# A change to a kernel

A Trainium2 kernel in Tile. Each change is traced through the code before it is run; then its result is given, and at the end why.

## The inputs

From the reference program:

~~~python
kernel_name = 'mk_metaformer_d4_conv_nhwc96_8481a1'
~~~

The reference program's inputs, by name, type and shape:

~~~text
x: float32 [4, 64, 64, 96]
L0_conv_ln_gamma: float32 [96]
L0_conv_ln_beta: float32 [96]
L0_conv_W_in: float32 [96, 4896]
L0_conv_b_in: float32 [4896]
L0_conv_W_out: float32 [96, 96]
L0_conv_b_out: float32 [96]
L0_ffn_W1: float32 [384, 96]
L0_ffn_b1: float32 [384]
L0_ffn_W2: float32 [96, 384]
L0_ffn_b2: float32 [96]
L1_conv_in_proj_w: float32 [384, 96]
L1_conv_conv_w: float32 [192, 1, 3, 3]
L1_conv_conv_b: float32 [192]
L1_conv_x_proj_weight: float32 [4, 38, 192]
L1_conv_dt_projs_weight: float32 [4, 192, 6]
L1_conv_dt_projs_bias: float32 [4, 192]
L1_conv_A_logs: float32 [768, 16]
L1_conv_Ds: float32 [768]
L1_conv_out_norm_w: float32 [192]
L1_conv_out_norm_b: float32 [192]
L1_conv_out_proj_w: float32 [96, 192]
L1_ffn_W1: float32 [384, 96]
L1_ffn_b1: float32 [384]
L1_ffn_W2: float32 [96, 384]
L1_ffn_b2: float32 [96]
L2_conv_in_proj_w: float32 [384, 96]
L2_conv_conv_w: float32 [192, 1, 3, 3]
L2_conv_conv_b: float32 [192]
L2_conv_x_proj_weight: float32 [4, 38, 192]
L2_conv_dt_projs_weight: float32 [4, 192, 6]
L2_conv_dt_projs_bias: float32 [4, 192]
L2_conv_A_logs: float32 [768, 16]
L2_conv_Ds: float32 [768]
L2_conv_out_norm_w: float32 [192]
L2_conv_out_norm_b: float32 [192]
L2_conv_out_proj_w: float32 [96, 192]
L2_ffn_W1: float32 [384, 96]
L2_ffn_b1: float32 [384]
L2_ffn_W2: float32 [96, 384]
L2_ffn_b2: float32 [96]
L3_conv_in_proj_w: float32 [384, 96]
L3_conv_conv_w: float32 [192, 1, 3, 3]
L3_conv_conv_b: float32 [192]
L3_conv_x_proj_w: float32 [4, 38, 192]
L3_conv_dt_w: float32 [4, 192, 6]
L3_conv_dt_b: float32 [4, 192]
L3_conv_A_logs: float32 [768, 16]
L3_conv_Ds: float32 [768]
L3_conv_ln_g: float32 [192]
L3_conv_ln_b: float32 [192]
L3_conv_out_proj_w: float32 [96, 192]
L3_ffn_W1: float32 [384, 96]
L3_ffn_b1: float32 [384]
L3_ffn_W2: float32 [96, 384]
L3_ffn_b2: float32 [96]
~~~

## The kernel

This version passes the check below. Parts that the changes do not touch are left out, as marked.

~~~python
from contextlib import ExitStack
import numpy as np
import concourse.bass as bass
import concourse.tile as tile
from concourse import mybir
from concourse._compat import with_exitstack
from concourse.masks import make_identity
F32 = mybir.dt.float32
F16 = mybir.dt.float16
BF16 = mybir.dt.bfloat16
F8 = mybir.dt.float8e5
AF = mybir.ActivationFunctionType
ALU = mybir.AluOpType
NB = 4
HW = 64
L = HW * HW
C = 96
NS = 16
DI = 192
R = 6
HID = 4 * C
T = 1024
MM = 512
G = MM // 128
NSTRIP = L // MM
SR = MM // HW
NSEG = L // T
PAD = HW + 2
CHUNKS = (((0, 0), (64, 1)), ((64, 0), (0, 1)), ((128, 0), (128, 1)))
NB3 = 96
NC2 = 2 * NS
XPW = NB3 + 2 * R
W_IN = 0
W_OUT = W_IN + 6 * 128
W_CW = W_OUT + 2 * C
W_CB = W_CW + 9 + 6
W_DTB = W_CB + 2
W_AL = W_DTB + 6
W_DS = W_AL + 6 * NS
W_LN = W_DS + 6
W_XP = W_LN + 4
W_SSM = W_XP + 6 * XPW
LG, LQ = C // 32, NS // 4
LT = LG * LQ
L0_GATE = 2 * C
L0_OUT = L0_GATE + C
L0_BIAS = L0_OUT + C
L0_BO = L0_BIAS + 3 * LT + 2 + 3
L0_N = L0_BO + C
F_W2 = HID
F_B1 = F_W2 + 3 * C
F_B2 = F_B1 + 3
F_N = F_B2 + C
class InOrder:
    def __init__(self, tc, engine):
        self.tc, self.engine, self.last = tc, engine, None
    def __getattr__(self, name):
        f = getattr(self.engine, name)
        def call(*a, **k):
            ins = f(*a, **k).ins
            if self.last is not None:
                self.tc.add_manual_dep(
                    ins,
                    self.last,
                    mybir.DependencyInfo(mybir.DependencyClass.NoSync, mybir.DependencyReason.DATA),
                    reason="in order",
                )
            self.last = ins.name
        return call
class Chain:
    def __init__(self, gen, need=False):
        self.gen, self.need, self.done = gen, need, False
@with_exitstack
def metaformer(ctx: ExitStack, tc: tile.TileContext, x, l0_ab, l0_rest, ssm, ffn, out):
    nc = tc.nc
    pe, act, dve, pool, sp = (
        InOrder(tc, e) for e in (nc.tensor, nc.scalar, nc.vector, nc.gpsimd, nc.sync)
    )
    pools = {
        n: ctx.enter_context(tc.tile_pool(name=f"sb{n}", bufs=n)) for n in (1, 2, 3, 4, 5, 6, 13)
    }
    dram = ctx.enter_context(tc.tile_pool(name="dram", bufs=6, space=bass.MemoryType.DRAM))
    pbc = ctx.enter_context(tc.tile_pool(name="pbc", bufs=2, space=bass.MemoryType.PSUM))
    def sb(bufs, tag, shape, dtype=F32):
        return pools[bufs].tile(shape, dtype, tag=tag, name=tag)
    def const(name, shape, dtype=F32):
        return pools[1].tile(shape, dtype, name=name)
    wides = []
    def wide():
        return wides[0].tile([128, T], F32, tag="bc", name="bc")
    banks = {"free": 2, "back": 0, "pool": pbc}
    def bank(name):
        banks["free"] -= 1
        return banks["pool"].tile([128, MM], F32, tag="ps", name=name)
    def release():
        banks["back"] += 1
    def settle():
        banks["free"] += banks["back"]
        banks["back"] = 0
    def exp_and_ln():
        act.preload_act_table_set("natural_log_exp_and_others")
    def pump(chain):
        if chain is None or chain.done:
            return False
        if callable(chain.need):
            if not chain.need():
                return False
        elif chain.need and banks["free"] < 1:
            return False
        try:
            chain.need = next(chain.gen)
        except StopIteration:
            chain.done = True
        return True
    def drain(chain, others=lambda: None, until=lambda: False):
        while chain is not None and not chain.done and not until():
            if not pump(chain):
                others()
            settle()
    exp_and_ln()
    ident = const("ident", [128, 128])
    make_identity(nc, ident)
    twice = const("twice", [128, 128])
# ... lines 124 to 127 left out
    stacked = twice[:, 0:64]
# ... lines 129 to 147 left out
    for layer in range(4):
# ... lines 149 to 159 left out
    class Norm:
        def __init__(self):
            t = sb(13, "norm", [128, 3, G])
            self.v, self.r, self.nm = (t[:, i, :] for i in range(3))
        def measure(self, src, width, e):
            st = sb(5, "st", [128, G, 6])
            mv = sb(5, "mv", [128, G, 2])
# ... lines 167 to 176 left out
        def settle(self):
            act.activation(self.r, self.r, AF.Exp, scale=-0.5)
            yield
            refine(self.r, self.v)
            pool.tensor_tensor(self.nm, self.nm, self.r, ALU.mult)
    def refine(r, v):
        t = sb(5, "t", [128, G])
        pool.tensor_tensor(t, r, r, ALU.mult)
        pool.tensor_tensor(t, t, v, ALU.mult)
        pool.tensor_scalar(t, t, -0.5, 1.5, ALU.mult, ALU.add)
        pool.tensor_tensor(r, r, t, ALU.mult)
    def normalise(dst, src, width, r, nm):
        for g in range(G):
            act.activation(
                dst[:, g, 0:width],
                src[:, g, 0:width],
                AF.Identity,
                bias=nm[:, g : g + 1],
                scale=r[:, g : g + 1],
            )
    def transpose_strip(ps, src, lo, hi):
        for g in range(G):
            pe.transpose(ps[0 : hi - lo, 128 * g : 128 * g + 128], src[:, g, lo:hi], ident)
    def tokens(d, s):
        return d[s * MM : (s + 1) * MM, :].rearrange("(g p) c -> p g c", p=128)
    class Weights:
        def __init__(self, layer):
            self.layer, self.xp = layer, None
            self.w = sb(2, "w", [128, W_XP])
            sp.dma_start(out=self.w, in_=ssm[layer - 1, :, 0:W_XP])
        def derive(self):
            w = self.w
            self.decay = sb(2, "decay", [128, 6 * NS])
            act.activation(self.decay, w[:, W_AL:W_DS], AF.Exp)
            dve.tensor_scalar(self.decay, self.decay, -1.0, None, ALU.mult)
            skip = sb(2, "skip", [128, 3])
            dve.tensor_tensor(skip, w[:, W_DS : W_DS + 3], w[:, W_DS + 3 : W_DS + 6], ALU.add)
            self.skip = sb(2, "skipd", [128, 3, 64])
            for c in range(3):
                dve.tensor_scalar(self.skip[:, c, :], stacked, skip[:, c : c + 1], None, ALU.mult)
        def load_xp(self):
            if self.xp is None:
                self.xp = sb(1, "xp", [128, 6 * XPW])
                sp.dma_start(out=self.xp, in_=ssm[self.layer - 1, :, W_XP:W_SSM])
        def derive_taps(self, some):
            if 0 in some:
                self.lo = sb(1, "tap_lo", [128, 9, 128])
                self.hi = sb(1, "tap_hi", [128, 6, 128])
            for t in some:
                src, dst = (ident, self.lo[:, t, :]) if t < 9 else (twice, self.hi[:, t - 9, :])
                act.activation(dst, src, AF.Copy, scale=self.w[:, W_CW + t : W_CW + t + 1])
    weights = {}
    class Image:
        pass
    def join_orders(im, s, hold):
        yr, yc = hold["in"].pop(s)
        if s + 1 < NSTRIP:
            load_y(im, s + 1, hold)
        cols_a, part_c = hold["cols"]
        yt = sb(2, "yt", [128, G, DI])
        def join(ps, g):
            t0, r0 = 128 * g, SR * s + 2 * g
            o, hi = ps[:, g % 2, 0:128], ps[:, g % 2, 128:DI]
            pe.matmul(o, yr[:, t0 : t0 + 128], ident, start=True, stop=False)
            for r in range(2):
                v = cols_a.rearrange("p (c r) -> p r c", r=HW)[:, r0 + r, :]
                pe.matmul(o[64 * r : 64 * r + 64], v, ident, start=False, stop=True)
            yield
            pe.matmul(hi, yc[:, t0 : t0 + 128], ident[0:64, 0:64], start=True, stop=False)
            for r in range(2):
                for k in range(2):
                    p = slice(64 * k, 64 * k + 64)
                    v = part_c.rearrange("p (c r) -> p r c", r=HW)[p, r0 + r, :]
                    q = 64 * r + 32 * k
                    pe.matmul(
                        hi[q : q + 32], v, ident[p, p], start=False, stop=True, tile_position=(64 * k, q)
                    )
        for pair in range(2):
            ps = bank("y_t")[:, 0 : 2 * DI].rearrange("p (g c) -> p g c", g=2)
            yield from join(ps, 2 * pair)
            yield
            yield from join(ps, 2 * pair + 1)
            yield
            act.copy(yt[:, 2 * pair : 2 * pair + 2, :], ps)
            release()
            yield pair == 0
        yield
# ... lines 264 to 266 left out
    def mixer_out(im, layer, s, hold):
        w = weights[layer].w
        yt, norm = hold.pop(("y", s))
        zl, zh, xr = load_z(im, s)
# ... lines 271 to 293 left out
        ps = bank("out_proj")
# ... lines 295 to 308 left out
    def load_x(im, s):
        xr = sb(2, "xr", [128, G, C])
        sp.dma_start(out=xr, in_=tokens(im.x, s))
        return xr
    def load_y(im, s, hold):
        t = slice(s * MM, (s + 1) * MM)
        yr, yc = sb(3, "pad0", [128, MM]), sb(3, "pad1", [64, MM])
        sp.dma_start(out=yc, in_=im.y[2, 0:64, t])
        sp.dma_start(out=yr[0:64], in_=im.y[0, 0:64, t])
        sp.dma_start(out=yr[64:128], in_=im.y[1, 0:64, t])
        hold["in"][s] = yr, yc
    def load_z(im, s):
        t = slice(s * MM, (s + 1) * MM)
        zl, zh = sb(2, "zl", [128, MM]), sb(2, "zh", [64, MM])
        sp.dma_start(out=zl, in_=im.z[0:128, t])
        sp.dma_start(out=zh, in_=im.z[128:DI, t])
        return zl, zh, load_x(im, s)
    def measure_x(im, s, hold):
        x1 = load_x(im, s)
        yield
        yield
        norm = Norm()
        yield from norm.measure(x1, C, 1e-5)
        hold["x", s] = x1, norm
    def feed_forward(im, layer, s, hold, dst):
        w1, w2, b = ffw[layer]
        x1, norm = hold.pop(("x", s))
# ... lines 336 to 341 left out
        ps = bank("ff_xt")
# ... lines 343 to 367 left out
        ps = bank("ff_y")
# ... lines 369 to 404 left out
        ps = bank("in_xt")
# ... lines 406 to 410 left out
    def project_in(im, layer, s, hold):
        w, xt = weights[layer].w, hold["xt"]
        pads = [sb(3, f"pad{i}", [128, SR + 2, PAD]) for i in range(2)]
        before = hold["pads"].get(s - 1)
        for i, p in enumerate(pads):
# ... lines 416 to 418 left out
            if s == 0:
                pool.memset(p[0:m, 0, :], 0.0)
            if s == NSTRIP - 1:
                pool.memset(p[0:m, SR + 1, :], 0.0)
        hold["pads"][s] = pads
        inner = slice(1, 1 + HW)
        for i, p in enumerate(pads):
            yield True
            ps = bank("in_proj")
            pe.matmul(ps, w[0:C, W_IN + 128 * i : W_IN + 128 * i + 128], xt, start=True, stop=True)
            yield
            v = ps.rearrange("p (h w) -> p h w", w=HW)
            m = 128 if i == 0 else 64
            act.copy(p[0:m, 1 : 1 + SR, inner], v[0:m])
            if i == 1:
                act.copy(p[64:128, 0:SR, inner], v[64:128])
            if before is not None:
                act.copy(before[i][0:m, SR + 1, inner], v[0:m, 0, :])
                act.copy(p[0:m, 0, inner], before[i][0:m, SR, inner])
            release()
        zs = []
        for i, m in ((0, 128), (1, 64)):
            yield True
            o = W_IN + 256 + 128 * i
            ps = bank("z")
            pe.matmul(ps[0:m], w[0:C, o : o + m], xt, start=True, stop=True)
            yield
            z = sb(2, "zl" if i == 0 else "zh", [m, MM])
            act.copy(z, ps[0:m])
            release()
            zs.append(z)
        hold["z"][s] = zs
    def take_in(im, layer, s, hold):
        yield from normalise_in(im, s, hold)
        yield
        yield from project_in(im, layer, s, hold)
    def gate_z(im, s, hold):
        if s < NSTRIP:
            for z in hold["z"][s]:
                act.activation(z, z, AF.Silu)
    def store_z(im, s, hold):
        if s < NSTRIP:
            t = slice(s * MM, (s + 1) * MM)
            for z, a in zip(hold["z"].pop(s), (0, 128)):
                sp.dma_start(out=im.z[a : a + z.shape[0], t], in_=z)
    def convolve(im, layer, s, hold):
        lo, hi = hold["pads"].pop(s)
        taps = weights[layer]
        w = taps.w
        raw = []
        groups = (
            [(taps.lo[:, t, :], lo[:, t // 3 : t // 3 + SR, t % 3 : t % 3 + HW]) for t in range(9)],
            [(taps.hi[:, t, :], hi[:, 0:SR, t : t + HW]) for t in range(3)]
            + [(taps.hi[0:64, 3 + t, :], hi[0:64, 2 : 2 + SR, t : t + HW]) for t in range(3)],
        )
        for i, group in enumerate(groups):
            ps = bank("conv")
            for at, (lhs, rhs) in enumerate(group):
                pe.matmul(ps, lhs, rhs, start=at == 0, stop=at == len(group) - 1)
                yield
            v = sb(1, f"u{i}", [128, MM])
            act.copy(v, ps)
            release()
            yield i == 0
            raw.append(v)
        for i, v in enumerate(raw):
            act.activation(v, v, AF.Silu, bias=w[:, W_CB + i : W_CB + i + 1])
        gate_z(im, s + 1, hold)
        exp_and_ln()
        yield
        yield
        store_z(im, s + 1, hold)
        t = slice(s * MM, (s + 1) * MM)
        cols_a, part_c = hold["cols"]
        sp.dma_start(out=im.u[0, 0:64, t], in_=raw[0][0:64])
        sp.dma_start(out=im.u[1, 0:64, t], in_=raw[0][64:128])
        sp.dma_start(out=im.u[2, 0:64, t], in_=raw[1][0:64])
        for p, src, dst, c0, nc_ in (
            (slice(0, 128), raw[0], cols_a, 0, HW),
            (slice(0, 64), raw[1], part_c, 0, HW // 2),
            (slice(64, 128), raw[1], part_c, HW // 2, HW // 2),
        ):
            pool.tensor_copy(
                dst[p].rearrange("p (c r) -> p r c", r=HW)[:, SR * s : SR * s + SR, :],
                src[p].rearrange("p (r c) -> p r c", c=HW)[:, :, c0 : c0 + nc_],
            )
            if p.start or p.stop == 128:
                yield
        if s == NSTRIP - 1:
            yield
            sp.dma_start(out=im.u[1, 64:128, :], in_=cols_a[0:64])
            sp.dma_start(out=im.u[0, 64:128, :], in_=cols_a[64:128])
            for k in range(2):
                sp.dma_start(
                    out=im.u[2, 64:128, k * L // 2 : (k + 1) * L // 2],
                    in_=part_c[64 * k : 64 * k + 64],
                )
    def between(im, layer, dst=None):
        hold = {"in": {}, "pads": {}, "z": {}}
        new = dram.tile([L, C], F32, tag="x", name="x") if dst is None else dst
        def columns():
            return sb(1, "cols_a", [128, L]), sb(1, "part_c", [128, L // 2])
        def first():
            if layer:
                cols_a, part_c = hold["cols"] = columns()
                sp.dma_start(out=cols_a[0:64], in_=im.y[1, 64:128, :])
                sp.dma_start(out=cols_a[64:128], in_=im.y[0, 64:128, :])
# ... lines 526 to 534 left out
        done = {"y": 0, "x": 0, "end": 0}
        def joins():
            for s in range(NSTRIP):
                yield lambda: done["x"] > s - 2
                yield True
                yield from join_orders(im, s, hold)
                done["y"] += 1
        def mixers():
            for s in range(NSTRIP):
                yield lambda: done["end"] > s - 2 and (layer == 0 or done["y"] > s)
                if layer:
                    yield from mixer_out(im, layer, s, hold)
                else:
                    yield from measure_x(im, s, hold)
                done["x"] += 1
        def feeds():
            for s in range(NSTRIP):
                yield lambda: done["x"] > s
                yield from feed_forward(im, layer, s, hold, new)
                done["end"] += 1
        yield [Chain(f()) for f in (feeds, mixers, joins)[: 3 if layer else 2]]
        if dst is not None:
            return
        def second():
            if layer + 1 not in weights:
                weights[layer + 1] = Weights(layer + 1)
                for _ in range(4):
                    yield
                weights[layer + 1].derive()
                for t in range(0, 15, 3):
                    yield
                    weights[layer + 1].derive_taps(range(t, t + 3))
            im.x = new
            im.u = dram.tile([3, 128, L], F32, tag="u", name="u")
            im.z = dram.tile([DI, L], F32, tag="z", name="z")
            hold["cols"] = columns()
            hold["in"][0] = load_x(im, 0)
            yield
            yield
        yield [Chain(second())]
        done = {"in": 0, "out": 0}
        def takes():
            for s in range(NSTRIP):
                yield lambda: done["out"] > s - 3
                yield from take_in(im, layer + 1, s, hold)
                done["in"] += 1
        def convolves():
            yield lambda: done["in"] > 0
            gate_z(im, 0, hold)
            exp_and_ln()
            yield
            yield
            store_z(im, 0, hold)
            for s in range(NSTRIP):
                yield lambda: done["in"] > min(s + 1, NSTRIP - 1)
                yield True
                yield from convolve(im, layer + 1, s, hold)
                done["out"] += 1
        yield [Chain(f()) for f in (convolves, takes)]
    class Job:
        def __init__(self, rounds, rate=1.4):
            self.rounds, self.rate, self.credit = rounds, rate, 0.0
            self.chains, self.done = [], False
        def step(self):
            self.credit = min(self.credit + self.rate, 3.0)
            while self.credit >= 1 and not self.done:
                self.credit -= 1
                while not self.done and all(c.done for c in self.chains):
                    self.chains = next(self.rounds, None)
                    self.done = self.chains is None
                if self.done:
                    break
                for c in self.chains:
                    pump(c)
        def finish(self):
            while not self.done:
                self.step()
                settle()
    class Item:
        def __init__(self, im, layer, d, seg, chunk):
            self.im, self.layer, self.d, self.seg, self.chunk = im, layer, d, seg, chunk
            self.first, self.last = (seg == 0, seg == NSEG - 1) if d == 0 else (seg == NSEG - 1, seg == 0)
    class Segment:
        pass
    def load_segment(item):
        sg = Segment()
        t = slice(item.seg * T, (item.seg + 1) * T)
        sg.steps = False
        sg.us = [sb(4, "u", [128, T]) for _ in range(3)]
        for c in range(3):
            sp.dma_start(out=sg.us[c], in_=item.im.u[c, :, t])
        weights[item.layer].load_xp()
        sg.bs = sb(2, "bs", [NB3, T], BF16)
        sg.cs = dram.tile([NC2, T], F32, tag="cs", name="cs")
        return sg
    def prepare_segment(item, sg):
        xp = weights[item.layer].xp
        rows = sg.rows = sb(1, "rows", [128, T])
        for k in range(2):
            cols = slice(k * MM, (k + 1) * MM)
            ps = bank("x_proj")
            for c in range(3):
                o = (3 * item.d + c) * XPW
                pe.matmul(
                    ps[0:XPW], xp[:, o : o + XPW], sg.us[c][:, cols], start=c == 0, stop=c == 2
                )
                if c:
                    yield
            bs = sg.bs[:, cols]
            act.copy(rows[0:XPW, cols], ps[0:XPW])
            sg.steps = k == 1
            act.copy(bs[0:32], ps[0:32])
            yield
            rem = rows[64:96, cols]
            dve.tensor_tensor(rem, ps[0:32], bs[0:32], ALU.subtract)
            release()
            yield
            for p in (32, 64):
                act.copy(bs[p : p + 32], rem)
            yield k == 0
        sp.dma_start(out=sg.cs, in_=rows[NC2 : 2 * NC2])
        pool.tensor_tensor(sg.bs[64:96], rows[64:96], sg.bs[64:96], ALU.subtract)
    def prepare_chunk(item):
        w, sg = weights[item.layer].w, item.sg
        i = 3 * item.d + item.chunk
        bias = w[:, W_DTB + i : W_DTB + i + 1]
        f = w[NB3 : NB3 + 2 * R, W_IN + 128 * i : W_IN + 128 * (i + 1)]
        delta, du = sb(2, "delta", [128, T]), sb(2, "du", [128, T])
        for k in range(2):
            cols = slice(k * MM, (k + 1) * MM)
            ps = bank("dt_proj")
            pe.matmul(ps, f, sg.rows[NB3 : NB3 + 2 * R, cols], start=True, stop=True)
            yield
            act.activation(delta[:, cols], ps, AF.Identity, bias=bias)
            release()
            yield k == 0
        act.activation(delta, delta, AF.Softplus)
        exp_and_ln()
        yield
        yield
        pool.tensor_tensor(du, delta, sg.us[item.chunk], ALU.mult)
        item.delta, item.du = delta, du
    def next_segment(items):
        sg = load_segment(items[0])
        for i in items:
            i.sg = sg
        yield
        yield
        yield True
        yield from prepare_segment(items[0], sg)
    def scans(stages, jobs, pac):
        items = [
            Item(im, layer, d, seg if d == 0 else NSEG - 1 - seg, chunk)
            for im, layer in stages
            for d in range(2)
            for seg in range(NSEG)
            for chunk in range(3)
        ]
        at = lambda q: items[q] if 0 <= q < len(items) else None
        sg = load_segment(items[0])
        for i in items[:3]:
            i.sg = sg
        drain(Chain(prepare_segment(items[0], sg), True))
        drain(Chain(prepare_chunk(items[0]), True))
        tiles = [(i, n) for i in items for n in range(NS)]
        last = len(tiles) - 1
        live = {}
        carries = {}
        per = 2 * NSEG * 3
        def start(i):
            if i.first:
                carries[i.chunk] = sb(2, f"carry{i.chunk}", [128, NS])
                pool.memset(carries[i.chunk], 0.0)
            i.carry = carries[i.chunk]
        def c_rows(k):
            i, n = tiles[k]
            c = live[k, "c"] = sb(6, "c", [128, T])
            for half in range(2):
                row = NS * half + n
                sp.dma_start(
                    out=c[64 * half : 64 * half + 64],
                    in_=i.sg.cs[row : row + 1, :].to_broadcast([64, T]),
                )
        def decays(k):
            i, n = tiles[k]
            da = live[k, "da"] = sb(3, "da", [128, T])
            at = (3 * i.d + i.chunk) * NS + n
            act.activation(da, i.delta, AF.Exp, scale=weights[i.layer].decay[:, at : at + 1])
        def b_rows(k):
            i, n = tiles[k]
            b = live[k, "b"] = wide()
            for half in range(2):
                cols = slice(half * MM, (half + 1) * MM)
                pe.matmul(
                    b[:, cols], sel[:, n, :], i.sg.bs[:, cols], start=True, stop=True
                )
        def scan(k, beside):
# ... lines 732 to 735 left out
            h = live[k, "h"] = sb(4, "h", [128, T])
            step = slice(None, None, -1 if i.d else 1)
            dve.tensor_tensor_scan(
                h[:, step],
                da[:, step],
                b[:, step],
                initial=i.carry[:, n : n + 1],
# ... lines 743 to 745 left out
        def carry(k):
            i, n = tiles[k]
            if not i.last:
                end = 0 if i.d else T - 1
                act.copy(i.carry[:, n : n + 1], live[k, "h"][:, end : end + 1])
        def times_c(k):
            i, n = tiles[k]
            c = live[k, "c"]
            pool.tensor_tensor(c, live.pop((k, "h")), c, ALU.mult)
        def add_quarters(i, v, lhs, start, stop):
            for k in range(2):
                for j in range(2):
                    p = slice(64 * j, 64 * j + 64)
                    o = 64 * (j ^ k)
                    pe.matmul(
                        i.acc[o : o + 64, j * MM : (j + 1) * MM],
                        lhs[p],
                        v[p, k * MM : (k + 1) * MM],
                        start=start,
                        stop=stop,
                        tile_position=(64 * j, o),
                    )
        def accumulate(k):
            i, n = tiles[k]
            h = live.pop((k, "c"))
            if n == 0:
                i.acc = pac.tile([128, T], F32, tag="acc", name="acc")
                if i.d == 0:
                    add_quarters(i, i.sg.us[i.chunk], weights[i.layer].skip[:, i.chunk, :], True, False)
                else:
                    add_quarters(i, i.yf, stacked, True, False)
            add_quarters(i, h, stacked, False, n == NS - 1)
        def take(i):
            i.y = sb(2, "y", [128, T])
            act.copy(i.y, i.acc)
        def store(i):
            for j in range(2):
                for k in range(2):
                    o = 64 * (j ^ k)
                    t = i.seg * T + k * MM
                    sp.dma_start(
                        out=i.im.y[i.chunk, 64 * j : 64 * j + 64, t : t + MM],
                        in_=i.y[o : o + 64, j * MM : (j + 1) * MM],
                    )
        chain = segment = None
        start(items[0])
        c_rows(0)
        c_rows(1)
        decays(0)
        decays(1)
        b_rows(0)
        working = []
        def work():
            while working and working[0].done:
                working.pop(0)
            if working:
                working[0].step()
        for k in range(last + 5):
            q, n = divmod(k, NS)
            if k <= last:
                item = items[q]
                nxt = at(q + 1)
                if n == 0:
                    if q % per == 0:
                        item.im.y = dram.tile([3, 128, L], F32, tag="y", name="y")
                        working += jobs[q // per]
                    if item.chunk == 2:
                        drain(segment, work, lambda: nxt.sg.steps)
                    chain = Chain(prepare_chunk(nxt), True) if nxt is not None else None
                if item.chunk == 1 and n == 4 and at(q + 2) is not None:
                    if q % per == per - 2:
                        for job in jobs[q // per][:1]:
                            while not job.done:
                                work()
                                settle()
                    segment = Chain(next_segment(items[q + 2 : q + 5]))
                if n == 8 and nxt is not None:
                    start(nxt)
                if n == 8 and nxt is not None and nxt.d == 1:
                    nxt.yf = sb(2, "y", [128, T])
                    sp.dma_start(out=nxt.yf, in_=nxt.im.y[nxt.chunk, :, nxt.seg * T : (nxt.seg + 1) * T])
            def beside():
                pump(chain)
                pump(segment)
                if n == 13:
                    drain(chain, work)
                    if item.chunk == 2:
                        drain(segment, work)
                work()
            full = items[(k - 4) // NS] if k >= 4 and (k - 4) % NS == NS - 1 else None
            if full is not None:
                take(full)
            if 0 <= k - 1 <= last:
                carry(k - 1)
            if k + 2 <= last:
                c_rows(k + 2)
                decays(k + 2)
            if k + 1 <= last:
                b_rows(k + 1)
            if 0 <= k - 1 <= last:
                times_c(k - 1)
            if k <= last:
                scan(k, beside)
            if full is not None:
                store(full)
            if 0 <= k - 3 <= last:
                accumulate(k - 3)
            settle()
        while working:
            work()
            settle()
    def gated(images, job, pac):
        blocks = [sb(4, "u", [128, T]) for _ in range(4)] + [sb(2, "w", [128, T])]
        for i, v in enumerate(blocks):
            n = min(T, 3 * LT * 128 - i * T)
            sp.dma_start(out=v[0:C, 0:n], in_=l0_ab[:, i * T : i * T + n])
        rest = blocks[-1][:, 3 * LT * 128 - 4 * T : T]
# ... lines 863 to 865 left out
        def block(kind, i):
            b = kind * LT + i
            return blocks[b // 8][0:C, b % 8 * 128 : b % 8 * 128 + 128]
        def col(i):
            return bias[:, i : i + 1]
        b_out = bias[:, L0_BO - L0_BIAS : L0_N - L0_BIAS]
        class Strip:
            pass
        def load(im, s):
            st = Strip()
            st.im, st.s = im, s
            st.xr = sb(2, "x1", [128, G, C])
            sp.dma_start(out=st.xr, in_=tokens(im.src, s))
            return st
        def prepare(st):
            norm, again = Norm(), Norm()
# ... lines 882 to 905 left out
            rows = sb(1, ("rows", "xp")[st.s % 2], [C, 2, MM])
# ... lines 907 to 943 left out
        def finish(st):
            y = sb(6, "c", [C, MM])
            dve.tensor_tensor(y, st.gate, acc[0:C], ALU.mult)
            xr = sb(2, "yt", [128, G, C])
            sp.dma_start(out=xr, in_=tokens(st.im.src, st.s))
            yield
            for g in range(G):
                pool.tensor_tensor(xr[:, g, :], xr[:, g, :], b_out, ALU.add)
            yield True
            ps = bank("l0_out")
            for g in range(G):
                pe.matmul(
                    ps[:, C * g : C * g + C],
                    y[:, 128 * g : 128 * g + 128],
                    rest[0:C, L0_OUT : L0_OUT + C],
                    start=True,
                    stop=True,
                )
            yield
            dve.tensor_tensor(
                xr, xr, ps[:, 0 : G * C].rearrange("p (g c) -> p g c", g=G), ALU.add
            )
            release()
            yield
            sp.dma_start(out=tokens(st.im.x, st.s), in_=xr)
        acc = pac.tile([128, MM], F32, tag="sum", name="sum")
# ... lines 970 to 973 left out
        def project(t):
            st, i = t["st"], t["i"]
            t["ab"] = wide()
            for kind in range(2):
                pe.matmul(
                    t["ab"][:, kind * MM : (kind + 1) * MM], block(kind, i), st.xn, start=True, stop=True
                )
        def recur(t):
            st, i, ab = t["st"], t["i"], t["ab"]
            g = i // LQ
            da = sb(3, "da", [128, T])[:, 0:MM]
            dve.scalar_tensor_tensor(da, ab[:, 0:MM], col(i), st.delta[g], ALU.add, ALU.mult)
            db = ab[:, MM:T]
            dve.scalar_tensor_tensor(db, db, col(LT + i), st.du[g], ALU.add, ALU.mult)
            h = t["h"] = sb(4, "h", [128, T])[:, 0:MM]
            dve.tensor_tensor_scan(
                h, da, db, initial=st.carry[:, i : i + 1], op0=ALU.mult, op1=ALU.add
            )
        def project_c(t):
            t["c"] = pac.tile([128, MM], F32, tag="c", name="c")
            pe.matmul(t["c"], block(2, t["i"]), t["st"].xn, start=True, stop=True)
        def times_c(t):
            st, i, h = t["st"], t["i"], t["h"]
            act.copy(st.carry[:, i : i + 1], h[:, MM - 1 : MM])
            c = sb(6, "c", [128, T])[:, 0:MM]
            act.activation(c, t["c"], AF.Identity, bias=col(2 * LT + i))
            pool.tensor_tensor(c, h, c, ALU.mult)
            t["h"] = c
        def accumulate(three):
            for t in three:
                g, q = divmod(t["i"], LQ)
                pe.matmul(
                    acc[32 * g : 32 * g + 32],
                    fold,
                    t["h"],
                    start=q == 0,
                    stop=q == LQ - 1,
                    tile_position=(0, 32 * g),
                )
        order = [LQ * g + q for q in range(LQ) for g in range(LG)]
        tiles = [(im, s, i) for im, s in strips for i in order]
        made = {}
        current, coming, carry = None, st, None
        def make(k):
# ... lines 1018 to 1021 left out
            if i == 0:
                drain(ahead, help_job)
                current = coming
                if s == 0:
                    carry = sb(2, "l0_carry", [128, LT])
                    pool.memset(carry, 0.0)
                    im.x = dram.tile([L, C], F32, tag="x", name="x")
                current.carry = carry
                ahead = None
                if k // LT + 1 < len(strips):
                    coming = load(*strips[k // LT + 1])
                    ahead = Chain(prepare(coming))
            made[k] = {"st": current, "i": i}
            project(made[k])
        def help_job():
            if job is not None and not job.done:
                job.step()
        make(0)
        for k in range(len(tiles) + 2):
            make(k + 1)
            if k < len(tiles):
                recur(made[k])
            if 0 <= k - 1 < len(tiles):
                project_c(made[k - 1])
                times_c(made[k - 1])
            if k > LG and (k - 2) % LG == LG - 1:
                three = [made.pop(j) for j in range(k - 1 - LG, k - 1)]
                accumulate(three)
                if three[-1]["i"] == LT - 1:
                    drain(ending, help_job)
                    ending = Chain(finish(three[-1]["st"]))
            for c in (ending, ahead, ahead, ahead):
                if c is not None:
                    pump(c)
            if k >= NSTRIP * LT and job is not None:
                job.step()
            settle()
        drain(ending, help_job)
        if job is not None:
            job.finish()
    images = [Image() for _ in range(NB)]
    for i, im in enumerate(images):
        im.src = x[i * L : (i + 1) * L, :]
        im.dst = out[i * L : (i + 1) * L, :]
    with tc.tile_pool(name="pbig", bufs=2, space=bass.MemoryType.PSUM) as wides_pool:
        wides.append(wides_pool)
        with tc.tile_pool(name="pl0", bufs=1, space=bass.MemoryType.PSUM) as pl0:
            gated(images, Job(between(images[0], 0), 2.6), pl0)
        stages = [(im, layer) for layer in range(1, 4) for im in images]
        jobs = []
        for at in range(len(stages)):
            jobs.append([])
            if at + 1 < len(stages):
                im, layer = stages[at + 1]
                jobs[-1].append(Job(between(im, layer - 1), 1.6))
            for im in {10: images[:2], 11: images[2:3]}.get(at, ()):
                jobs[-1].append(Job(between(im, 3, im.dst), 2.6))
        with tc.tile_pool(name="pac", bufs=1, space=bass.MemoryType.PSUM) as pac:
            scans(stages, jobs, pac)
    with tc.tile_pool(name="pend", bufs=6, space=bass.MemoryType.PSUM) as pend:
        banks.update(free=6, back=0, pool=pend)
        Job(between(images[-1], 3, images[-1].dst), 3).finish()
def _layer0(W_in, b_in, W_out, b_out, gamma, beta):
    o = 3 * C
    def tiles(v):
        v = v.reshape(*v.shape[:-2], LG, 32, LQ, 4)
        n = v.ndim
        v = v.transpose(*range(n - 4), n - 4, n - 2, n - 1, n - 3)
        return v.reshape(*v.shape[:-4], LT, 128)
    ab = tiles(W_in[:, o:].reshape(C, 3, C, NS)).reshape(C, 3 * LT * 128)
    rest = np.zeros((128, L0_N), np.float32)
    rest[:C, :L0_GATE] = np.concatenate([W_in[:, i * C : (i + 1) * C] for i in (2, 0)], 1)
    rest[:C, L0_GATE:L0_OUT] = W_in[:, C : 2 * C]
    rest[:C, L0_OUT:L0_BIAS] = W_out
    a = L0_BIAS + 3 * LT
    rest[:, L0_BIAS:a] = tiles(b_in[o:].reshape(3, C, NS)).reshape(3 * LT, 128).T
    rest[:C, a : a + 2] = np.stack([b_in[i * C : (i + 1) * C] for i in (2, 0)], 1)
    a += 2
    rest[:C, a : a + 3] = np.stack([b_in[C : 2 * C], gamma, beta], 1)
    rest[:, L0_BO:L0_N] = b_out
    return np.ascontiguousarray(ab), rest
def _chunks(v):
    v = v.reshape(2, 2, DI, -1)
    v = [np.concatenate([v[:, o, c : c + 64] for c, o in halves], 1) for halves in CHUNKS]
    return np.stack(v, 1).transpose(2, 0, 1, 3)
def _scan(in_w, conv_w, conv_b, xp_w, dt_w, dt_b, A_logs, Ds, ln_w, ln_b, out_w):
    w = np.zeros((128, W_SSM), np.float32)
    twice = np.r_[128:DI, 128:DI]
    xp = np.zeros((128, 2, 3, XPW), np.float32)
    for d in range(2):
        for chunk, halves in enumerate(CHUNKS):
            for k, (ch, order) in enumerate(halves):
                t = xp_w[2 * d + order].T[ch : ch + 64]
                v = xp[64 * k : 64 * k + 64, d, chunk]
                v[:, NS * order : NS * order + NS] = t[:, R : R + NS]
                v[:, NC2 + NS * order : NC2 + NS * order + NS] = t[:, R + NS :]
                v[:, NB3 + R * order : NB3 + R * order + R] = t[:, :R]
    w[:, W_XP:W_SSM] = xp.reshape(128, -1)
    t = in_w.T
    w[:C, W_IN : W_IN + 448] = np.concatenate([t[:, :128], t[:, twice], t[:, DI:]], 1)
    dt = np.zeros((2 * R, 2, 3, 128), np.float32)
    for d in range(2):
        for chunk, halves in enumerate(CHUNKS):
# ... lines 1125 to 1130 left out
    taps = conv_w.reshape(DI, 9)
# ... lines 1132 to 1141 left out
def _ffn(W1, b1, W2, b2):
    w = np.zeros((128, F_N), np.float32)
    w[:C, :HID] = W1.T
    w[:, F_W2:F_B1] = W2.T.reshape(3, 128, C).transpose(1, 0, 2).reshape(128, -1)
    w[:, F_B1:F_B2] = b1.reshape(3, 128).T
    w[:, F_B2:F_N] = b2
    return w
# ... lines 1149 to 1156 left out
def kernel(**inputs):
# ... lines 1158 to 1173 left out
    args = [nc.dram_tensor(n, a.shape, mybir.dt.from_np(a.dtype), kind="ExternalInput").ap() for n, a in arrays.items()]
    args.append(nc.dram_tensor("out_0", (NB * L, C), F32, kind="ExternalOutput").ap())
# ... lines 1176 to 1180 left out
~~~

## The check

Each version is built for the chip and then run in the instruction-level simulator with its race detector on. The run must end, and the outputs must be finite and agree with the reference within bounds. A version can fail by a data race, a semaphore race, a deadlock, NaN or inf, wrong values, a read of memory that it has not written, or a refusal by the build. The simulator fills memory that was never written with NaN and refuses most reads of bytes that still belong to an earlier tile. Tile gives a tile its slot at its first write; tiles of one tag take their slots in the order in which the code first writes them, while other ready work may be reordered; a deadlock over slots is found when the kernel is built. The race detector takes semaphore waits and drains, with what follows from them, as order. Queue order serves between TensorE's matmuls and transposes, except in the row-tile case below; on another engine it does not order a compute instruction's write after an earlier compute instruction's read, whatever the distance. It also counts as data races, when nothing orders them, two engines on one PSUM bank and 32-partition quadrant, reads included; two matmuls from different row tiles of one tiling mode into one bank and quadrant; and two Pool instructions in which different Q7 cores both read or both write the same 16 partitions, the cores being counted from each operand's start partition. A wait on an engine's compute instruction covers its earlier compute instructions. Most reads of SBUF or PSUM bytes last written under another tensor's name are refused, padding included.

## Change 1, to the kernel above

~~~diff
--- before.py
+++ after.py
@@ -51,13 +51,25 @@
 F_B1 = F_W2 + 3 * C
 F_B2 = F_B1 + 3
 F_N = F_B2 + C
+def columns(lhs, rhs, place):
+    n = int(np.prod(rhs.shape[1:])) * (4 if rhs.dtype == F32 else 1)
+    if place is None:
+        return n
+    rows, cols = lhs.shape[0], int(np.prod(lhs.shape[1:]))
+    return n / (max(1, 128 // max(rows, 32)) * max(1, 128 // max(cols, 32)))
+PACE = (2.0, 1600), (2.2, 1800), (2.6, 2000)
 class InOrder:
     def __init__(self, tc, engine):
         self.tc, self.engine, self.last = tc, engine, None
+        self.columns = 0
     def __getattr__(self, name):
         f = getattr(self.engine, name)
         def call(*a, **k):
             ins = f(*a, **k).ins
+            if name == "matmul":
+                self.columns += columns(a[1], a[2], k.get("tile_position"))
+            elif name == "transpose":
+                self.columns += columns(a[1], a[2], None)
             if self.last is not None:
                 self.tc.add_manual_dep(
                     ins,
@@ -220,11 +232,11 @@
                 sp.dma_start(out=self.xp, in_=ssm[self.layer - 1, :, W_XP:W_SSM])
         def derive_taps(self, some):
             if 0 in some:
-                self.lo = sb(1, "tap_lo", [128, 9, 128])
-                self.hi = sb(1, "tap_hi", [128, 6, 128])
+                self.taps = sb(1, "taps", [128, 15, 64])
             for t in some:
-                src, dst = (ident, self.lo[:, t, :]) if t < 9 else (twice, self.hi[:, t - 9, :])
-                act.activation(dst, src, AF.Copy, scale=self.w[:, W_CW + t : W_CW + t + 1])
+                act.activation(
+                    self.taps[:, t, :], stacked, AF.Copy, scale=self.w[:, W_CW + t : W_CW + t + 1]
+                )
     weights = {}
     class Image:
         pass
@@ -463,21 +475,53 @@
                 sp.dma_start(out=im.z[a : a + z.shape[0], t], in_=z)
     def convolve(im, layer, s, hold):
         lo, hi = hold["pads"].pop(s)
-        taps = weights[layer]
-        w = taps.w
+        w, taps = weights[layer].w, weights[layer].taps
         raw = []
-        groups = (
-            [(taps.lo[:, t, :], lo[:, t // 3 : t // 3 + SR, t % 3 : t % 3 + HW]) for t in range(9)],
-            [(taps.hi[:, t, :], hi[:, 0:SR, t : t + HW]) for t in range(3)]
-            + [(taps.hi[0:64, 3 + t, :], hi[0:64, 2 : 2 + SR, t : t + HW]) for t in range(3)],
-        )
-        for i, group in enumerate(groups):
+        half = MM // 2
+        def rows(k, first):
+            return slice(first + SR // 2 * k, first + SR // 2 * (k + 1))
+        def tap_lo(ps, t):
+            for k in range(2):
+                for j in range(2):
+                    p, o = slice(64 * j, 64 * j + 64), 64 * (j ^ k)
+                    pe.matmul(
+                        ps[o : o + 64, half * k : half * (k + 1)],
+                        taps[p, t, :],
+                        lo[p, rows(k, t // 3), t % 3 : t % 3 + HW],
+                        start=t == 0,
+                        stop=t == 8,
+                        tile_position=(64 * j, o),
+                    )
+        def tap_hi(ps, t):
+            m, first = (128, 0) if t < 3 else (64, 2)
+            for k in range(2):
+                pe.matmul(
+                    ps[64 * k : 64 * k + 64, 0:half],
+                    taps[0:m, 9 + t, :],
+                    hi[0:m, rows(k, first), t % 3 : t % 3 + HW],
+                    start=t == 0,
+                    stop=t == 5,
+                    tile_position=(0, 64 * k),
+                )
+        for i, (tap, n) in enumerate(((tap_lo, 9), (tap_hi, 6))):
             ps = bank("conv")
-            for at, (lhs, rhs) in enumerate(group):
-                pe.matmul(ps, lhs, rhs, start=at == 0, stop=at == len(group) - 1)
-                yield
+            for t in range(n):
+                tap(ps, t)
+                if t % 2:
+                    yield
+            yield
             v = sb(1, f"u{i}", [128, MM])
-            act.copy(v, ps)
+            if i == 0:
+                act.copy(v[:, 0:half], ps[:, 0:half])
+                for j in range(2):
+                    act.copy(v[64 * j : 64 * j + 64, half:MM], ps[64 - 64 * j : 128 - 64 * j, half:MM])
+            else:
+                for k in range(2):
+                    for j in range(2):
+                        act.copy(
+                            v[64 * j : 64 * j + 64, half * k : half * (k + 1)],
+                            ps[64 * k : 64 * k + 64, 0:half],
+                        )
             release()
             yield i == 0
             raw.append(v)
@@ -591,21 +635,37 @@
                 yield from convolve(im, layer + 1, s, hold)
                 done["out"] += 1
         yield [Chain(f()) for f in (convolves, takes)]
+    load = {"now": 0, "most": 1}
+    def slot():
+        load["now"] = max(0, min(load["now"], 4 * load["most"]) - load["most"])
+    def pumped(chain):
+        before = pe.columns
+        moved = pump(chain)
+        load["now"] += pe.columns - before
+        return moved
     class Job:
-        def __init__(self, rounds, rate=1.4):
-            self.rounds, self.rate, self.credit = rounds, rate, 0.0
+        def __init__(self, rounds, rate, share=0):
+            self.rounds, self.rate, self.share, self.credit = rounds, rate, share, 0.0
             self.chains, self.done = [], False
-        def step(self):
-            self.credit = min(self.credit + self.rate, 3.0)
-            while self.credit >= 1 and not self.done:
+        def step(self, paced=False):
+            if paced:
+                load["most"] = self.share
+            self.credit = min(self.credit + self.rate, 8.0 if paced else 3.0)
+            rounds = 0
+            while self.credit >= 1 and not self.done and rounds < 3:
+                if paced and load["now"] >= load["most"]:
+                    break
                 self.credit -= 1
+                rounds += 1
                 while not self.done and all(c.done for c in self.chains):
                     self.chains = next(self.rounds, None)
                     self.done = self.chains is None
                 if self.done:
                     break
                 for c in self.chains:
-                    pump(c)
+                    if not paced or load["now"] < load["most"]:
+                        pumped(c)
+                self.chains = self.chains[1:] + self.chains[:1]
         def finish(self):
             while not self.done:
                 self.step()
@@ -620,13 +680,19 @@
         sg = Segment()
         t = slice(item.seg * T, (item.seg + 1) * T)
         sg.steps = False
-        sg.us = [sb(4, "u", [128, T]) for _ in range(3)]
-        for c in range(3):
+        sg.us = []
+        def load_u(c):
+            sg.us.append(sb(4, "u", [128, T]))
             sp.dma_start(out=sg.us[c], in_=item.im.u[c, :, t])
+        sg.load_u = load_u
+        load_u(0)
+        load_u(1)
+        return sg
+    def load_rest(item, sg):
+        sg.load_u(2)
         weights[item.layer].load_xp()
         sg.bs = sb(2, "bs", [NB3, T], BF16)
         sg.cs = dram.tile([NC2, T], F32, tag="cs", name="cs")
-        return sg
     def prepare_segment(item, sg):
         xp = weights[item.layer].xp
         rows = sg.rows = sb(1, "rows", [128, T])
@@ -638,8 +704,7 @@
                 pe.matmul(
                     ps[0:XPW], xp[:, o : o + XPW], sg.us[c][:, cols], start=c == 0, stop=c == 2
                 )
-                if c:
-                    yield
+                yield
             bs = sg.bs[:, cols]
             act.copy(rows[0:XPW, cols], ps[0:XPW])
             sg.steps = k == 1
@@ -678,7 +743,9 @@
         sg = load_segment(items[0])
         for i in items:
             i.sg = sg
-        yield
+        for _ in range(4):
+            yield
+        load_rest(items[0], sg)
         yield
         yield True
         yield from prepare_segment(items[0], sg)
@@ -692,6 +759,7 @@
         ]
         at = lambda q: items[q] if 0 <= q < len(items) else None
         sg = load_segment(items[0])
+        load_rest(items[0], sg)
         for i in items[:3]:
             i.sg = sg
         drain(Chain(prepare_segment(items[0], sg), True))
@@ -795,11 +863,11 @@
         decays(1)
         b_rows(0)
         working = []
-        def work():
+        def work(paced=False):
             while working and working[0].done:
                 working.pop(0)
             if working:
-                working[0].step()
+                working[0].step(paced)
         for k in range(last + 5):
             q, n = divmod(k, NS)
             if k <= last:
@@ -809,14 +877,16 @@
                     if q % per == 0:
                         item.im.y = dram.tile([3, 128, L], F32, tag="y", name="y")
                         working += jobs[q // per]
+                    chain = None
+                if n == 4 and nxt is not None:
                     if item.chunk == 2:
                         drain(segment, work, lambda: nxt.sg.steps)
-                    chain = Chain(prepare_chunk(nxt), True) if nxt is not None else None
-                if item.chunk == 1 and n == 4 and at(q + 2) is not None:
+                    chain = Chain(prepare_chunk(nxt), True)
+                if item.chunk == 1 and n == 2 and at(q + 2) is not None:
                     if q % per == per - 2:
                         for job in jobs[q // per][:1]:
                             while not job.done:
-                                work()
+                                job.step()
                                 settle()
                     segment = Chain(next_segment(items[q + 2 : q + 5]))
                 if n == 8 and nxt is not None:
@@ -825,13 +895,14 @@
                     nxt.yf = sb(2, "y", [128, T])
                     sp.dma_start(out=nxt.yf, in_=nxt.im.y[nxt.chunk, :, nxt.seg * T : (nxt.seg + 1) * T])
             def beside():
-                pump(chain)
-                pump(segment)
+                slot()
+                pumped(chain)
+                pumped(segment)
                 if n == 13:
                     drain(chain, work)
                     if item.chunk == 2:
                         drain(segment, work)
-                work()
+                work(True)
             full = items[(k - 4) // NS] if k >= 4 and (k - 4) % NS == NS - 1 else None
             if full is not None:
                 take(full)
@@ -1073,9 +1144,9 @@
             jobs.append([])
             if at + 1 < len(stages):
                 im, layer = stages[at + 1]
-                jobs[-1].append(Job(between(im, layer - 1), 1.6))
+                jobs[-1].append(Job(between(im, layer - 1), *PACE[layer > 1]))
             for im in {10: images[:2], 11: images[2:3]}.get(at, ()):
-                jobs[-1].append(Job(between(im, 3, im.dst), 2.6))
+                jobs[-1].append(Job(between(im, 3, im.dst), *PACE[2]))
         with tc.tile_pool(name="pac", bufs=1, space=bass.MemoryType.PSUM) as pac:
             scans(stages, jobs, pac)
     with tc.tile_pool(name="pend", bufs=6, space=bass.MemoryType.PSUM) as pend:
~~~

### Trace

1. Hunks in order.
- `columns`, `PACE`, `InOrder.columns`: Python counters, no instruction.
- `derive_taps`: tags `tap_lo` and `tap_hi` become one tag `taps` [128, 15, 64], built from `stacked`.
- `convolve`: `tap_lo` issues four 64×64 tiled matmuls per tap into one "conv" bank; `tap_hi` issues two column-tiled matmuls per tap; the copies out of PSUM are re-cut; yields move.
- `load`, `slot`, `pumped`, `Job.step(paced)`: pacing and rotation of chains.
- `load_segment` loads `us[0]`, `us[1]`; `load_rest` loads `us[2]`, `xp`, and makes `bs`, `cs`.
- `prepare_segment`: one more yield.
- `next_segment`, `scans`: call `load_rest`; `chain` starts at n == 4, `segment` at n == 2.
- `work(paced)`, `beside`, the `Job(...)` rates.

2. `tap_lo`, addresses. `ps = bank("conv")` is [128, 512] fp32, 2 KiB per partition, exactly one bank. `half` = 256. For one tap, in issue order:
- (k0, j0): rows 0–63, `o` = 0, partitions 0–63, columns 0–255.
- (k0, j1): rows 64–127, `o` = 64, partitions 64–127, columns 0–255.
- (k1, j0): rows 0–63, `o` = 64, partitions 64–127, columns 256–511.
- (k1, j1): rows 64–127, `o` = 0, partitions 0–63, columns 256–511.

`rows(k, first)` is `slice(first + 4k, first + 4k + 4)`. The largest is t = 8, k = 1: rows 6–9 of the 10-row pad, columns 2–65 of 66. Each moving operand has 4 × 64 = 256 elements, equal to the output width. All indices are in bounds, and each `tile_position` equals the start partitions of operands and output.

3. Do two row tiles write one bank and quadrant? The second matmul uses row tile 64 and writes quadrants 2 and 3. The third, issued directly after, uses row tile 0 and writes quadrants 2 and 3 of the same bank. Both have the 64×64 tiling mode. The fourth (row tile 64, quadrants 0 and 1) is followed by tap 1's first (row tile 0, quadrants 0 and 1). The pattern repeats for t = 0, t = 4 and t = 8 alike. The Trainium skill, "PSUM — Partial Sum Buffer", states that different row tiles may not reach one bank at the same time, that software must synchronise them, and that disjoint columns inside a bank and quadrant still collide. What orders the pair? `InOrder` adds `mybir.DependencyClass.NoSync` edges, which give queue order and no semaphore. The check refuses queue order across row tiles and lists this pair as a data race. No drain or wait is printed between `(k0, j1)` and `(k1, j0)`; they sit in one call of `tap` with no yield.

4. Comparison with the passing tiled code, to see why it escaped. `add_quarters` writes `i.acc[o : o + 64, j * MM : (j + 1) * MM]` on a [128, 1024] tile. The column range follows `j`, the row tile, so row tile 0 owns the first bank and row tile 64 the second. In `tap_lo` the column range follows `k` and both halves lie in one bank. `join` writes `hi[q : q + 32]` with `q = 64 * r + 32 * k`: row tile 0 reaches quadrants 0 and 2, row tile 64 quadrants 1 and 3, never the same one. Neither shares a bank and quadrant between row tiles; `tap_lo` does. The suspicion of step 3 stands: a race on the first strip convolved.

5. Accumulation flags in `tap_lo`. At t = 0 all four matmuls carry `start=True`. The same skill page states that a first matmul clears the written-bits over the whole bank on the quadrants it writes. (k0, j0) sets bits on quadrants 0–1, columns 0–255; (k1, j1) then clears quadrants 0–1 and sets only columns 256–511. Likewise (k1, j0) clears what (k0, j1) set on quadrants 2–3. At t = 1 both k = 0 matmuls find their bits clear and overwrite, so tap 0 is lost for the first four rows of every strip. This is a second fault. It takes effect at t = 1, after the colliding pair of t = 0. Whether the builder tests for two open groups is not printed, and nothing is rested on it.

6. `tap_hi`. Outputs are `ps[0:64, 0:256]` and `ps[64:128, 0:256]`, different quadrants, so the two starts do not clear each other. The row position is 0 throughout. For t < 3 the contraction covers 128 rows of `hi[:, rows(k, 0)]`, rows 0–7, which `project_in` writes on the upper half through `p[64:128, 0:SR, inner]`. For t ≥ 3 it reads partitions 0–63, rows 2–9, with taps 12–14, as the old `taps.hi[0:64, 3 + t]` did. The reads cover the same bytes as before, and the groups are sound.

7. Copies out. For i = 0, `v[:, 0:half]` takes k = 0, where `o` = 64j. For k = 1, channel half j lies at `64 * (j ^ 1)` = 64 − 64j, which is the slice `ps[64 - 64 * j : 128 - 64 * j]`. For i = 1, each k block is copied to both halves of `v`, restoring the duplicate that `twice` produced. Every byte of `v` is written, every byte read from `ps` was written by a matmul, and only ScalarE reads the bank.

8. `taps`. `stacked = twice[:, 0:64]` is [128, 64], matching `self.taps[:, t, :]`. `second` calls `derive_taps(range(t, t + 3))` for t = 0, 3, 6, 9, 12, writing all 15 before `convolves` is yielded. The fill of `twice` is left out; its use in `add_quarters` fits two stacked identities. The size falls from 7680 to 3840 bytes per partition.

9. Tag `u`, four slots. At chunk 1, n = 2, the current `us[0..2]` hold three. `load_u(0)` takes the fourth. `load_u(1)` needs the current `us[0]`, last read by `accumulate` at n == 0 of chunk 0, long issued. `load_u(2)` needs `us[1]`, read by `accumulate(k - 3)` at n = 3. The loads come at n = 2 with the first yield; the four yields put `load_rest` at n = 6, after that read. No slot cycle appears here.

10. Chain timing. `chain = None` at n == 0 is accepted by `pump` and `drain`. At chunk 2, n == 4, `drain(segment, ..., nxt.sg.steps)` precedes `prepare_chunk(nxt)`, so `sg.rows` is written before its read. `decays(k + 2)` first needs `nxt.delta` at n = 14, and `drain(chain, work)` at n == 13 completes it. `Job(between(...), 2.6)` has `share` 0 but steps unpaced, so the load test is skipped. Bank grants remain guarded by `banks["free"] < 1` in `pump`.

11. Left out and not judged: the bodies of `scan`, `first`, `feed_forward`, `mixer_out`, `normalise_in`, and part of `project_in`; the effect of chain rotation on their slots cannot be fully run.

12. Weighing. The row-tile collision of steps 3–4 is present on every schedule and is met at t = 0 of the first `tap_lo`, during the job run in `gated`. The lost tap of step 5 is equally certain but follows it. A slot deadlock from the new pacing is possible, and no printed line shows one. The forecast is a data race on the "conv" bank.

Verdict before the run: it fails with a data race (chance of passing: 3 in 100).

### Result

The version failed with a data race.

~~~text
PsumBankConflict: PSUM bank conflict (core 0): PE WRITE(conv_6151) and the earlier PE WRITE(conv_6151) both use PSUM bank 1, partitions 64-95, and nothing orders them: the earlier instruction is PE instruction #1341 and engine PE is only synchronized with PE instructions through #1335. PSUM collision: two Tensor Engine matmuls from different row tiles (stationary operands at SBUF partitions 64 and 0, tiling mode 64x64) write the same PSUM bank quadrant (partitions 64-127 and 64-127) without ordering. The PE array runs different row tiles of one tiling mode concurrently; on trn2 this is NRT error 1004 (PSUM_COLLISION) at 4 or more fp32 columns per matmul and silently wrong sums at 1-2 columns.
Prior Instruction I-6153 :  PE Matmult out=[dt.float32@conv_6151_set+32768:[[512, 64], [1, 256]]] in=[dt.float32@pad0_5809_set+42240:[[660, 64], [66, 4], [1, 64]], dt.float32@taps_5665_set+61440:[[960, 64], [1, 64]]] start_tensor_calc=True stop_tensor_calc=False tile_size=(64, 64) tile_position=(64, 64) 
Current Instruction I-6154 :  PE Matmult out=[dt.float32@conv_6151_set+33024:[[512, 64], [1, 256]]] in=[dt.float32@pad0_5809_set+264:[[660, 64], [66, 4], [1, 64]], dt.float32@taps_5665_set:[[960, 64], [1, 64]]] start_tensor_calc=True stop_tensor_calc=False tile_size=(64, 64) tile_position=(0, 64) 
~~~

## Trying a fix

Steps 3 and 4 found this fault: I-6153 is their (k0, j1), stationary at partition 64, and I-6154 their (k1, j0), stationary at 0; both write partitions 64-127 of bank 1. PE is synchronised only through #1335, before #1341. Each row tile needs its own bank, which also cures step 5.

~~~diff
--- before.py
+++ after.py
@@ -486,5 +486,5 @@
                     p, o = slice(64 * j, 64 * j + 64), 64 * (j ^ k)
                     pe.matmul(
-                        ps[o : o + 64, half * k : half * (k + 1)],
+                        ps[j][o : o + 64, 0:half],
                         taps[p, t, :],
                         lo[p, rows(k, t // 3), t % 3 : t % 3 + HW],
@@ -505,5 +505,5 @@
                 )
         for i, (tap, n) in enumerate(((tap_lo, 9), (tap_hi, 6))):
-            ps = bank("conv")
+            ps = bank("conv") if i else [bank("conv"), bank("conv")]
             for t in range(n):
                 tap(ps, t)
@@ -513,7 +513,11 @@
             v = sb(1, f"u{i}", [128, MM])
             if i == 0:
-                act.copy(v[:, 0:half], ps[:, 0:half])
-                for j in range(2):
-                    act.copy(v[64 * j : 64 * j + 64, half:MM], ps[64 - 64 * j : 128 - 64 * j, half:MM])
+                for k in range(2):
+                    for j in range(2):
+                        o = 64 * (j ^ k)
+                        act.copy(
+                            v[64 * j : 64 * j + 64, half * k : half * (k + 1)],
+                            ps[j][o : o + 64, 0:half],
+                        )
             else:
                 for k in range(2):
@@ -523,5 +527,6 @@
                             ps[64 * k : 64 * k + 64, 0:half],
                         )
-            release()
+            for _ in range(2 - i):
+                release()
             yield i == 0
             raw.append(v)
@@ -632,5 +637,5 @@
             for s in range(NSTRIP):
                 yield lambda: done["in"] > min(s + 1, NSTRIP - 1)
-                yield True
+                yield lambda: banks["free"] > 1
                 yield from convolve(im, layer + 1, s, hold)
                 done["out"] += 1
~~~

Row tile j now writes only bank j, and its two row halves start groups in different quadrants, so neither the collision nor the lost first tap remains. The four array tiles stay in use. Both "ps" slots are taken together, so the new guard waits for two free; chains that hold a bank can always go on and return it. The risk is an ordering or slot fault in the re-paced schedule, including left-out bodies, that the first race hid. Chance of passing: 64 in 100.

The patched version passed the check.

The pass confirms that giving each row tile its own bank removes the collision; the patched version was not run on a chip. The patch cures the fault and keeps all four array tiles in use. It gives up a bank: the first group holds both "ps" slots, half of each unused, and waits for `banks["free"] > 1`, so no other chain can hold a bank meanwhile. The try's "Each row tile needs its own bank" is stricter than the rule: a wait between the pair would also order it, and so would disjoint quadrants for the row tiles, which would leave only two of the four array tiles in use. Its claim that chains holding a bank can always go on rests in part on left-out lines of `mixer_out`, `feed_forward` and `normalise_in`. No run tested that guard or the lost first tap alone.

## Why change 1 failed

The Trainium skill, "PSUM — Partial Sum Buffer", gives the rule: different row tiles of one tiling mode may not write one bank and quadrant unsynchronised, disjoint columns included. Before the change each group used full-width matmuls from row position 0 into its bank, so no second row tile existed there.

A chip would be harmed: at 256 columns per matmul that page gives error 1004.

The trace in hindsight. Step 3 decided it, and step 4 rightly set `add_quarters` apart. Its "Neither shares a bank and quadrant between row tiles" is too wide for `join`: the opening `pe.matmul(hi, yc[:, t0 : t0 + 128], ...)` writes all four quadrants from rows 0–63, quadrants 1 and 3 included, and the sentence holds only among the `hi[q : q + 32]` matmuls, whose stationary operand is 64×32 against that one's 64×128. Step 9's "last read by `accumulate`" is false for `d == 1`, where `accumulate` reads `i.yf` and the last read of `us[0]` is the `du` product in `prepare_chunk`; its read of `us[1]` by `accumulate(k - 3)` at n = 3 likewise exists only for `d == 0`. Step 1's "one more yield" for `prepare_segment` is one per half, so two per segment. None of these touched the outcome. Step 9's "n = 6" rested on the left-out lines of `scan` calling `beside` once per trip, and step 8 inferred the left-out fill of `twice`. The failing version was built and ran, which settles step 12's slot deadlock and step 5's doubt about a refusal by the builder; the patched version passed with the same pacing code and the new guard. The lost tap of step 5 was never seen in a run, since the race stopped the failing version and the patch removed both. Step 12's placing in `gated` is likely; the message does not name it.

To carry over. When a matmul is split into tiles with `tile_position`, list row tile, bank and quadrant for each output: two row tiles of one tiling mode must not write the same bank and quadrant unsynchronised, even in disjoint columns. Check too that no two open groups with `start=True` share a bank and quadrant.
